# A change to a kernel

A Trainium2 kernel in Tile for eight cores. Each change is traced through the code before it is run; then its result is given, and at the end why.

## The inputs

From the reference program:

~~~python
kernel_name = 'mk_cond_seq_d1_seqx_r4_af4df1'
~~~

The reference program's inputs, by name, type and shape, before any split over the cores:

~~~text
x: bfloat16 [16, 256, 256]
cond_1024: bfloat16 [16, 256]
L0_cond_ln_g: bfloat16 [256]
L0_cond_ln_b: bfloat16 [256]
L0_cond_Wg: bfloat16 [256, 256]
L0_cond_bg: bfloat16 [256]
L0_cond_Wb: bfloat16 [256, 256]
L0_cond_bb: bfloat16 [256]
L0_cond_Wqkv: bfloat16 [768, 256]
L0_cond_bqkv: bfloat16 [768]
L0_cond_Wp: bfloat16 [256, 256]
L0_cond_bp: bfloat16 [256]
L0_cond_W1: bfloat16 [1024, 256]
L0_cond_b1: bfloat16 [1024]
L0_cond_W2: bfloat16 [256, 1024]
L0_cond_b2: bfloat16 [256]
~~~

## The kernel

This version passes the check below.

~~~python
from concourse import mybir
import concourse.bass as bass
from concourse.libnrt import (
    PhysicalAddress,
    get_dma_mask_from_physical,
    logical_to_physical_core_id,
)
AF = mybir.ActivationFunctionType
OP = mybir.AluOpType
ET = mybir.EngineType
BF = mybir.dt.bfloat16
F32 = mybir.dt.float32
PSUM = bass.MemoryType.PSUM
EPS = 1e-5
SHIFT = 64.0
H, HD = 16, 16
def input_shard_spec():
    ax = ("core_a", "core_b", "hbm")
    return {"x": (ax, None, None), "cond_1024": (ax, None)}
class Plan:
    LAT = {"PE": 0.20, "DVE": 0.14, "ACT": 0.16, "POOL": 0.16, "SP": 0.0}
    def __init__(self, slots):
        self.ops, self.slots = [], slots
    def op(self, eng, dur, prio, fn, deps=(), at=0.0, acq=None, rel=()):
        o = dict(eng=eng, dur=dur, prio=prio, fn=fn, deps=[d for d in deps if d], at=at, acq=acq, rel=list(rel), n=len(self.ops))
        self.ops.append(o)
        return o
    def run(self, heat, warm_at, heat_until):
        free = {e: 9.2 for e in self.LAT}
        avail = dict(self.slots)
        pending_rel = []
        todo, order, gaps = list(self.ops), [], []
        while todo:
            best = None
            for o in todo:
                if any("end" not in d for d in o["deps"]):
                    continue
                r = o["at"]
                for d in o["deps"]:
                    same = d["eng"] == o["eng"]
                    r = max(r, d["end"] + (0.0 if same and o["eng"] in ("PE", "SP") else self.LAT[d["eng"]]))
                if o["acq"]:
                    if avail[o["acq"]] == 0:
                        rel = [t for t, g in pending_rel if g == o["acq"]]
                        if not rel:
                            continue
                        r = max(r, min(rel))
                t = max(r, free[o["eng"]])
                o["r"], o["t"] = r, t
                if best is None or (t, o["prio"], o["n"]) < (best["t"], best["prio"], best["n"]):
                    best = o
            assert best is not None, [o["prio"] for o in todo]
            o = best
            if o["acq"]:
                if avail[o["acq"]]:
                    avail[o["acq"]] -= 1
                else:
                    pending_rel.remove(min(x for x in pending_rel if x[1] == o["acq"]))
            dur = o["dur"] * (1.63 if o["eng"] == "PE" and o["t"] < warm_at else 1.0)
            gap = o["t"] - free[o["eng"]]
            if o["eng"] == "PE" and gap > 0.1 and o["t"] < heat_until:
                n = max(1, int(round((1.0 if o["t"] < 11.5 else 0.85) * gap / (0.131 if o["t"] > warm_at else 0.213))))
                order.append((free["PE"], -1, heat(n)))
            o["end"] = o["t"] + dur
            free[o["eng"]] = o["end"]
            for tag in o["rel"]:
                pending_rel.append((o["end"] + 0.15, tag))
            for x in [x for x in pending_rel if x[0] <= o["t"]]:
                pending_rel.remove(x)
                avail[x[1]] += 1
            todo.remove(o)
            order.append((o["t"], o["n"], o["fn"]))
        order.sort(key=lambda x: (x[0], x[1]))
        return order
def kernel(tc, ins, outs):
    nc = tc.nc
    with (
        tc.tile_pool(name="const", bufs=1) as cp,
        tc.tile_pool(name="work", bufs=2) as wp,
        tc.tile_pool(name="pexp", bufs=4) as ep,
        tc.tile_pool(name="ps_s", bufs=2, space=PSUM) as ps_s,
        tc.tile_pool(name="ps_o", bufs=2, space=PSUM) as ps_o,
        tc.tile_pool(name="ps_m", bufs=2, space=PSUM) as ps_m,
        tc.manual_schedule(engines={ET.PE, ET.Activation, ET.DVE, ET.Pool, ET.SP}),
    ):
        body(tc, nc, ins, outs, cp, wp, ep, ps_s, ps_o, ps_m)
def body(tc, nc, ins, outs, cp, wp, ep, ps_s, ps_o, ps_m):
    out = outs[0]
    x = ins["x"]
    W = {k[8:]: v for k, v in ins.items() if k.startswith("L0_cond_")}
    V, G, P, S = nc.vector, nc.gpsimd, nc.tensor, nc.scalar
    pl = Plan({"s": 1, "O": 2, "m": 2})
    op = pl.op
    BASE = 8.7
    def sb(shape, dt, name):
        return cp.tile(shape, dt, name=name)
    xs = [sb([128, 2, 256], BF, f"xs{b}") for b in range(2)]
    wg = sb([128, 2, 256], BF, "wg")
    wb = sb([128, 2, 256], BF, "wb")
    wqkv = [sb([128, 3, 256], BF, f"wqkv{i}") for i in range(2)]
    wpr = sb([128, 2, 256], BF, "wpr")
    cond = sb([2, 256], BF, "cond")
    rows = sb([4, 256], BF, "rows")
    bqkv = sb([1, 768], BF, "bqkv")
    bpb = sb([128, 256], BF, "bpb")
    xb = [sb([128, 2, 256], BF, f"xb{b}") for b in range(2)]
    def ld_w(t, src):
        nc.sync.dma_start(out=t[:], in_=src.rearrange("(n p) d -> p n d", p=128))
    def ld_r(eng, i, n):
        eng.dma_start(out=rows[i : i + 1, :], in_=W[n][None, :])
    nc.sync.dma_start(out=xs[0][:], in_=x[0].rearrange("(p j) d -> p j d", p=128))
    ld_w(wg, W["Wg"])
    ld_w(wb, W["Wb"])
    nc.sync.dma_start(out=cond[:], in_=ins["cond_1024"][:, :])
    ld_w(wqkv[0], W["Wqkv"][0:384])
    ld_r(nc.sync, 3, "bb")
    ld_r(nc.sync, 1, "ln_b")
    nc.sync.dma_start(out=xs[1][:], in_=x[1].rearrange("(p j) d -> p j d", p=128))
    ld_w(wqkv[1], W["Wqkv"][384:768])
    ld_w(wpr, W["Wp"])
    nc.sync.dma_start(out=bpb[:], in_=W["bp"][None, :].broadcast_to([128, 256]))
    T_X0, T_WG, T_WB, T_COND, T_WQ0, T_ROWS, T_BQ, T_X1, T_WQ1, T_WP = 11.02, 11.45, 11.84, 11.86, 12.75, 13.0, 12.4, 13.7, 14.3, 17.5
    ident = sb([128, 128], BF, "ident")
    warm = sb([128, 256], BF, "warm")
    neghalf = sb([128, 2], F32, "neghalf")
    cmat = sb([128, 2, 2, 128], BF, "cmat")
    mcol = sb([128, 1], BF, "mcol")
    ones = sb([1, 128], BF, "ones")
    bq_pad = sb([1, 16, 32], BF, "bq_pad")
    bvr = sb([1, 256], BF, "bvr")
    wqT = sb([128, 2, 16, 32], BF, "wqT")
    wkT = sb([128, 2, 16, 32], BF, "wkT")
    wvT = sb([128, 2, 256], BF, "wvT")
    vaug = [sb([128, 2, 16, 17], BF, f"vaug{b}") for b in range(2)]
    kc = sb([128, 1], F32, "kc")
    V.memset(ident[:], 0.0)
    V.memset(warm[:], 0.0)
    V.memset(neghalf[:], -0.5)
    G.affine_select(
        out=ident[:], in_=ident[:], compare_op=OP.not_equal, fill=1.0, base=0,
        pattern=[[-1, 128]], channel_multiplier=1,
    )
    ld_r(G, 0, "ln_g")
    ld_r(G, 2, "bg")
    G.dma_start(out=bqkv[:], in_=W["bqkv"][None, :])
    V.memset(cmat[:], -1.0 / 256.0)
    V.memset(mcol[:], 1.0 / 256.0)
    V.memset(bq_pad[:], 0.0)
    for t in range(2):
        V.tensor_tensor(cmat[:, t, t, :], cmat[:, t, t, :], ident[:], op=OP.add)
    V.memset(bq_pad[0:1, :, 16:17], -SHIFT)
    V.memset(ones[:], 1.0)
    for b in range(2):
        V.memset(vaug[b][:, :, :, 16:17], 1.0)
    V.tensor_reduce(kc[:], ident[:].rearrange("p (i s) -> p s i", s=32)[:, 16, :], mybir.AxisListType.X, OP.add)
    zero = warm[:].rearrange("p (h s) -> p h s", s=16)
    for t in (wqT, wkT):
        for k in range(2):
            S.copy(t[:, k, :, 16:32], zero)
    pw = ps_s.tile([128, 2, 512], F32, name="pw", tag="s")
    hot = {"dst": pw[:, 0, 0:256]}
    def heat(n):
        def go():
            d = hot["dst"]
            if d is not None:
                for _ in range(n):
                    P.matmul(d, warm[:, 0:128], warm[:, 0 : d.shape[-1]], start=True, stop=True)
        return go
    T = {}
    def pt_(key, pool, shape, dt, tag):
        T[key] = pool.tile(shape, dt, name=key, tag=tag)
        return T[key]
    st = [sb([128, 2, 6], F32, f"st1{b}") for b in range(2)]
    mv = [sb([128, 2, 2], F32, f"mv1{b}") for b in range(2)]
    rs = [sb([128, 2], F32, f"rs1{b}") for b in range(2)]
    z = [sb([128, 2, 256], BF, f"z1{b}") for b in range(2)]
    zdep = [[], []]
    def ln1(b, prio, at):
        for j in range(2):
            def f1(j=j):
                V.bn_stats(st[b][:, j, :], xs[b][:, j, :])
            def f2(j=j):
                V.bn_aggr(mv[b][:, j, :], st[b][:, j, :])
            def f3(j=j):
                V.tensor_scalar(rs[b][:, j : j + 1], mv[b][:, j, 1:2], EPS, None, op0=OP.add)
            def f4(j=j):
                G.tensor_tensor(rs[b][:, j : j + 1], rs[b][:, j : j + 1], neghalf[:, 0:1], op=OP.pow)
            on_v = True
            def f5(j=j, eng=V if on_v else G):
                eng.tensor_scalar(z[b][:, j, :], xs[b][:, j, :], mv[b][:, j, 0:1], rs[b][:, j : j + 1], op0=OP.subtract, op1=OP.mult)
            a = op("DVE", 0.335, prio + j, f1, at=at[j])
            a = op("DVE", 0.075, prio + j - 1.5, f2, [a], at=15.2 if b else 0)
            a = op("DVE", 0.07, prio + j - 1.5, f3, [a])
            a = op("POOL", 0.505, prio + j, f4, [a])
            zdep[b].append(op("DVE" if on_v else "POOL", 0.256 if on_v else 1.19, prio + j - 1.5, f5, [a]))
    ln1(0, 2, (T_X0, T_X0))
    def transposes(dst, w, blocks, k):
        for n, i in enumerate(blocks):
            P.transpose(dst[:, k, 128 * n : 128 * n + 128], w[:, i, 128 * k : 128 * k + 128], ident[:])
    def wtrans(name, w, nb, prio, at, evs):
        def f(k):
            def go():
                if k == 0:
                    pt_(name, ps_m, [128, 2, 128 * nb], BF, "m")
                transposes(T[name], w, range(nb), k)
            return go
        a = op("PE", 0.066 * nb, prio, f(0), at=at, acq="m")
        a = op("PE", 0.066 * nb, prio, f(1), [a])
        r = []
        for n, (eng, dur, fn) in enumerate(evs):
            r.append(op(eng, dur, prio + 0.1 * n, (lambda fn=fn: fn(T[name])), [a] + r[-1:], rel=["m"] if n == len(evs) - 1 else []))
        return r
    wTg, wTb = sb([128, 2, 256], BF, "wTg"), sb([128, 2, 256], BF, "wTb")
    dg = wtrans("p_wg", wg, 2, 3, T_WG, [("ACT", 0.478, lambda p: S.copy(wTg[:], p[:]))])
    db = wtrans("p_wb", wb, 2, 4, T_WB, [("ACT", 0.478, lambda p: S.copy(wTb[:], p[:]))])
    def wq_half(i, prio, at, eng):
        e, d = (S.copy, 0.264) if eng == "ACT" else (V.tensor_copy, 0.331)
        hs = slice(8 * i, 8 * i + 8)
        def pv_(p, c):
            return p[:].rearrange("p k (h d c) -> p k h d c", h=8, c=3)[:, :, :, :, c]
        return wtrans(f"p_wqkv{i}", wqkv[i], 3, prio, at, [
            (eng, d, lambda p: e(wkT[:, :, hs, 0:16], pv_(p, 1))),
            (eng, d, lambda p: e(wqT[:, :, hs, 0:16], pv_(p, 0))),
            (eng, d, lambda p: e(wvT[:, :, 128 * i : 128 * i + 128].rearrange("p k (h d) -> p k h d", h=8), pv_(p, 2))),
        ])
    condT = sb([128, 2, 2], BF, "condT")
    cols = sb([128, 2, 4], F32, "cols")
    A = sb([128, 2, 2], F32, "A")
    B = sb([128, 2, 2], F32, "B")
    g_ = sb([128, 2, 2], F32, "g_")
    b_ = sb([128, 2, 2], F32, "b_")
    def f_pc():
        pc = pt_("pc", ps_o, [128, 2, 2], BF, "O")
        for c in range(2):
            P.transpose(pc[:, c, :], cond[:, 128 * c : 128 * c + 128], ident[0:2, 0:2])
    def f_pr():
        pr = pt_("pr", ps_o, [128, 2, 4], BF, "O")
        for c in range(2):
            P.transpose(pr[:, c, :], rows[:, 128 * c : 128 * c + 128], ident[0:4, 0:4])
    def f_pgb():
        pgb = pt_("pgb", ps_o, [128, 2, 2, 2], F32, "O")
        for i, wt in enumerate((wTg, wTb)):
            for c in range(2):
                for k in range(2):
                    P.matmul(pgb[:, i, c, :], wt[:, k, 128 * c : 128 * c + 128], condT[:, k, :], start=(k == 0), stop=(k == 1))
    def col(i):
        return cols[:, :, i : i + 1].broadcast_to([128, 2, 2])
    a = op("PE", 0.06, 5, f_pc, at=T_COND, acq="O")
    dc = op("DVE", 0.067, 2, lambda: V.tensor_copy(condT[:], T["pc"][:]), [a], rel=["O"])
    a = op("PE", 0.06, 5, f_pr, at=T_ROWS, acq="O")
    dr = op("DVE", 0.067, 2, lambda: V.tensor_copy(cols[:], T["pr"][:]), [a], rel=["O"])
    dgb = op("PE", 0.22, 6, f_pgb, [dc, dg[0], db[0]], acq="O")
    d1 = op("DVE", 0.073, 5, lambda: V.tensor_tensor(g_[:], T["pgb"][:, 0, :, :], col(2), op=OP.add), [dgb, dr])
    d2 = op("DVE", 0.073, 5.5, lambda: V.tensor_tensor(b_[:], T["pgb"][:, 1, :, :], col(3), op=OP.add), [dgb, dr, d1], rel=["O"])
    dA = op("DVE", 0.073, 5, lambda: V.tensor_tensor(A[:], g_[:], col(0), op=OP.mult), [d1])
    d3 = op("DVE", 0.073, 5, lambda: V.tensor_tensor(g_[:], g_[:], col(1), op=OP.mult), [dA])
    dB = op("DVE", 0.073, 5, lambda: V.tensor_tensor(B[:], g_[:], b_[:], op=OP.add), [d2, d3])
    dwq = [wq_half(0, 7, T_WQ0, "ACT"), wq_half(1, 16, T_WQ1, "ACT")]
    bqr = bqkv[:].rearrange("o (h d c) -> o h d c", h=H, c=3)
    bqc = sb([128, 4], F32, "bqc")
    bvc = sb([128, 2], F32, "bvc")
    def f_bqc():
        p = pt_("pbq", ps_o, [128, 6], F32, "O")
        for g in range(4):
            P.matmul(p[:, g : g + 1], bq_pad[:, 4 * g : 4 * g + 4, :], ones[:, 0:1], start=True, stop=True)
        for c in range(2):
            P.matmul(p[:, 4 + c : 5 + c], bvr[:, 128 * c : 128 * c + 128], ones[:, 0:1], start=True, stop=True)
    def f_bqe():
        V.tensor_copy(bqc[:], T["pbq"][:, 0:4])
        V.tensor_copy(bvc[:], T["pbq"][:, 4:6])
    a1 = op("POOL", 0.336, 6, lambda: G.tensor_copy(bq_pad[0:1, :, 0:16], bqr[:, :, :, 0]), at=T_BQ)
    a2 = op("POOL", 0.336, 7, lambda: G.tensor_copy(bvr[:].rearrange("o (h d) -> o h d", h=H), bqr[:, :, :, 2]), at=T_BQ)
    a = op("PE", 0.3, 11.5, f_bqc, [a1, a2], acq="O")
    dbq = op("DVE", 0.14, 9, f_bqe, [a], rel=["O"])
    for b in range(2):
        op("POOL", 1.2, 300, lambda b=b: G.tensor_tensor(xb[b][:], xs[b][:], bpb[:][:, None, :].broadcast_to([128, 2, 256]), op=OP.add), at=24.0)
    hc = [sb([128, 2, 256], BF, f"hc{b}") for b in range(2)]
    qT = [sb([128, 4, 256], BF, f"qT{b}") for b in range(2)]
    kT = [sb([128, 4, 256], BF, f"kT{b}") for b in range(2)]
    hf = [sb([128, 2], F32, f"hf{b}") for b in range(2)]
    hm = [sb([128, 2], BF, f"hm{b}") for b in range(2)]
    qb = [sb([128, 4], F32, f"qb{b}") for b in range(2)]
    vb = [sb([128, 2], F32, f"vb{b}") for b in range(2)]
    mz = sb([128, 2], F32, "mz")
    def h_all(b, prio):
        mtag, mpool = "O", ps_o
        def f_pm():
            pm = pt_(f"pm{b}", mpool, [128, 2], F32, mtag)
            for c in range(2):
                for t in range(2):
                    P.matmul(pm[:, c : c + 1], z[b][:, t, 128 * c : 128 * c + 128], mcol[:], start=(t == 0), stop=(t == 1))
        def f_z(c):
            def go():
                if c == 0:
                    if b == 0:
                        p = pt_("pz0", ps_s, [128, 2, 512], F32, "s")
                        T["pzv0"] = [p[:, 0, 0:256]]
                    else:
                        p = pt_("pz1", ps_m, [128, 2, 256], F32, "m")
                        T["pzv1"] = [p[:, i, :] for i in range(2)]
                elif b == 0:
                    T["pzv0"].append(pt_("pz0c", ps_m, [128, 256], F32, "m")[:])
                for t in range(2):
                    zt = z[b][:, t, 128 * c : 128 * c + 128]
                    if b == 0:
                        P.matmul(T["pzv0"][c], zt, cmat[:, t, :, :], start=(t == 0), stop=(t == 1))
                    else:
                        P.matmul(T["pzv1"][c][:, 128 * t : 128 * t + 128], zt, ident[:], start=True, stop=True)
            return go
        def f_hc(c):
            if b == 0:
                return lambda: V.tensor_scalar(hc[0][:, c, :], T["pzv0"][c], A[:, c, 0:1], None, op0=OP.mult)
            return lambda: V.tensor_scalar(hc[1][:, c, :], T["pzv1"][c], mz[:, c : c + 1], A[:, c, 1:2], op0=OP.subtract, op1=OP.mult)
        zc_ = 0.262 if b == 0 else 0.131
        am = op("PE", 0.11, prio - 0.1 if b else prio + 0.1, f_pm, zdep[b], acq=mtag)
        a0 = op("PE", zc_, prio, f_z(0), zdep[b], acq="s" if b == 0 else "m")
        a1 = op("PE", zc_, prio + 0.2, f_z(1), [a0], acq="m" if b == 0 else None)
        if b == 0:
            dh = [op("DVE", 0.392, prio, f_hc(0), [a0, dA])]
            dh.append(op("ACT", 0.358, prio, lambda: S.activation(hc[b][:, 1, :], T[f"pzv{b}"][1], AF.Copy, scale=A[:, 1, b : b + 1]), [a1, dA], rel=["m"]))
            am_ = am
        else:
            am_ = op("DVE", 0.067, prio - 1, lambda: V.tensor_copy(mz[:], T["pm1"][:]), [am])
            dh = [op("DVE", 0.45, prio, f_hc(0), [a1, dA, am_])]
            dh.append(op("DVE", 0.45, prio, f_hc(1), [a1, dA, am_], rel=["m"]))
        a = op("DVE", 0.071, prio - 1, lambda: V.tensor_tensor(hf[b][:], T[f"pm{b}"][:], A[:, :, b], op=OP.mult), [am_, dA], rel=[mtag])
        dm = op("DVE", 0.071, prio - 1, lambda: V.tensor_tensor(hm[b][:], hf[b][:], B[:, :, b], op=OP.add), [a, dB])
        return dh, dm
    def qbias(b, g0, ng, prio, dm, tag, pool):
        def f():
            p = pt_(f"pqb{b}{g0}", pool, [128, 4], F32, tag)
            for g in range(g0, g0 + ng):
                for k in range(2):
                    P.matmul(p[:, g : g + 1], wqT[:, k, 4 * g : 4 * g + 4, :], hm[b][:, k : k + 1], start=(k == 0), stop=(k == 1))
        a = op("PE", 0.055 * ng, prio, f, [dm] + [dwq[i][1] for i in range(2) if 2 * i < g0 + ng and 2 * i + 2 > g0], acq=tag)
        return op("DVE", 0.073, prio - 0.5, lambda: V.tensor_tensor(qb[b][:, g0 : g0 + ng], T[f"pqb{b}{g0}"][:, g0 : g0 + ng], bqc[:, g0 : g0 + ng], op=OP.add), [a, dbq], rel=[tag])
    def qk(b, which, g0, ng, prio, dh, dbias, act):
        wt, dst = (wqT, qT) if which == "q" else (wkT, kT)
        nm = f"p{which}{b}{g0}"
        inz = b == 0 and g0 == 0
        def f(g):
            def go():
                if g == 0 and inz:
                    T[nm] = T["pz0"][:, 1:2, 0:256] if which == "q" else pw[:, 1:2, 0:256]
                elif g == 0:
                    T[nm] = pt_(nm, ps_m, [128, ng, 256], F32, "m")[:]
                for k in range(2):
                    P.matmul(T[nm][:, g, :], wt[:, k, 4 * (g0 + g) : 4 * (g0 + g) + 4, :], hc[b][:, k, :], start=(k == 0), stop=(k == 1))
            return go
        w = dwq[g0 // 2][1 if which == "q" else 0]
        a = None
        for g in range(ng):
            a = op("PE", 0.262, prio, f(g), dh + [w, a], acq="m" if g == 0 and not inz else None)
        def ev():
            d, p = dst[b][:, g0 : g0 + ng, :], T[nm]
            if which == "q":
                V.tensor_tensor(d, p, qb[b][:, g0 : g0 + ng][:, :, None].broadcast_to([128, ng, 256]), op=OP.add)
            elif act:
                S.activation(d, p, AF.Identity, bias=kc[:])
            else:
                V.tensor_tensor(d, p, kc[:][:, :, None].broadcast_to([128, ng, 256]), op=OP.add)
        return op("ACT" if act else "DVE", 0.15 + 0.21 * ng if act else 0.07 + 0.267 * ng, prio - 0.4, ev, [a, dbias], rel=["s"] if inz else ["m"])
    def v_(b, c, prio, dh):
        nm = f"pv{b}{c}"
        def f():
            p = pt_(nm, ps_m, [128, 2, 128], F32, "m")
            for j in range(2):
                for k in range(2):
                    P.matmul(p[:, j, :], hc[b][:, k, 128 * j : 128 * j + 128], wvT[:, k, 128 * c : 128 * c + 128], start=(k == 0), stop=(k == 1))
        a = op("PE", 0.27, prio, f, dh + [dwq[c][2]], acq="m")
        return op("DVE", 0.331, prio - 0.4, lambda: V.tensor_copy(vaug[b][:, :, 8 * c : 8 * c + 8, 0:16], T[nm][:].rearrange("p j (h d) -> p j h d", d=HD)), [a], rel=["m"])
    def vbias(b, prio, dm):
        def f():
            tg, po = ("O", ps_o) if b == 0 else ("m", ps_m)
            p = pt_(f"pvb{b}", po, [128, 2], F32, tg)
            for c in range(2):
                for k in range(2):
                    P.matmul(p[:, c : c + 1], wvT[:, k, 128 * c : 128 * c + 128], hm[b][:, k : k + 1], start=(k == 0), stop=(k == 1))
        a = op("PE", 0.11, prio, f, [dm, dwq[0][2], dwq[1][2]], acq="O" if b == 0 else "m")
        return op("DVE", 0.073, prio - 0.4, lambda: V.tensor_tensor(vb[b][:], T[f"pvb{b}"][:], bvc[:], op=OP.add), [a, dbq], rel=["O" if b == 0 else "m"])
    units = []
    for hp in range(8):
        units.append((0, hp // 4, None, [(i, 0, 2 * hp + i, 0, 2) for i in range(2)]))
    for c in range(2):
        for j in range(2):
            for ip in range(2):
                units.append((1, c, j, [(i, 256 * gg, 8 * c + 4 * gg + 2 * ip + i, j, 1) for gg in range(2) for i in range(2)]))
    s_t, p_t, o_t = {}, {}, {}
    def scores(u):
        b, c, j, hs = units[u]
        s = s_t[u] = ps_s.tile([128, 2, 512], F32, name="s")
        if u == 0:
            o_tile((0, 0, None))
        for lo in range(0, len(hs), 2):
            for kt in range(2):
                for i, off, h, j0, nj in hs[lo : lo + 2]:
                    r, g, nq = 32 * (h % 4), h // 4, 128 * nj
                    P.matmul(
                        s[:, i, off + kt * nq : off + kt * nq + nq],
                        kT[b][r : r + 32, g, 128 * kt : 128 * kt + 128],
                        qT[b][r : r + 32, g, 128 * j0 : 128 * j0 + nq],
                        start=True, stop=True, tile_position=(r, 0),
                    )
    def expo(u):
        p = p_t[u] = ep.tile([128, 2, 512], BF, name="pe")
        S.activation(p[:], s_t[u][:], AF.Exp)
    def o_tile(key):
        if key not in o_t:
            o_t[key] = ps_o.tile([128, 512], F32, name="O", tag="O")
            hot["dst"] = o_t[key][:, 272:512]
    def oview(key):
        return o_t[key][:, 0:272].rearrange("p (j h d) -> p j h d", j=2, h=8)
    def okey(u):
        b, c, j, _ = units[u]
        return (b, c, j if b == 1 and c == 1 else None)
    def pv(u):
        b, c, j, hs = units[u]
        key = okey(u)
        o_tile(key)
        O, p = oview(key), p_t[u]
        for i, off, h, j0, nj in hs:
            for jj in range(nj):
                for kt in range(2):
                    o = off + kt * 128 * nj + 128 * jj
                    P.matmul(O[:, jj + (j0 if key[2] is None else 0), h % 8, :], p[:, i, o : o + 128], vaug[b][:, kt, h, :], start=(kt == 0), stop=(kt == 1))
        if u == 15:
            hot["dst"] = None
        elif okey(u + 1) != key:
            o_tile(okey(u + 1))
    aT, at_, rc_ = {}, {}, {}
    okf = sb([128, 2, 2, 2, 16], BF, "okf")
    onec = sb([128, 1], BF, "onec")
    fix = sb([128, 1026], BF, "fix")
    cnt = fix[0:1, 0:2].bitcast(mybir.dt.int32)
    FULL = 128 * 128
    okd = []
    V.memset(onec[:], 1.0)
    def flags(key, prio, dep):
        b, c, j = key
        js = slice(0, 2) if j is None else slice(j, j + 1)
        n = js.stop - js.start
        for i, (lim, cmp) in enumerate(((1e-30, OP.is_gt), (1e30, OP.is_lt))):
            def f(i=i, lim=lim, cmp=cmp):
                G.tensor_scalar(okf[:, i, b, js, 8 * c : 8 * c + 8], rc_[key][:, 0:n, :, 0], lim, None, op0=cmp)
            okd.append(op("POOL", 0.2, prio, f, [dep]))
    def count():
        def f1():
            pt_("pok", ps_m, [1, 128], F32, "m")
            P.matmul(T["pok"][:], onec[:], okf[:].rearrange("p i b j h -> p (i b j h)"), start=True, stop=True)
        def f2():
            with nc.allow_low_precision(reason="a count of 0/1 flags, at most 16384"):
                V.tensor_reduce(cnt, T["pok"][:], mybir.AxisListType.X, OP.add)
        a = op("PE", 0.05, 300, f1, okd, acq="m")
        return op("DVE", 0.2, 300, f2, [a], rel=["m"])
    def norm(key, prio, deps, dvb):
        b, c, j = key
        nj = 2 if j is None else 1
        def f1():
            if key == (1, 1, 1):
                hot["dst"] = ps_s.tile([128, 2, 512], F32, name="hot", tag="s")[:, 0, 0:256]
            rc = rc_[key] = wp.tile([128, 2, 8, 1], F32, name="rc", bufs=5)
            V.reciprocal(rc[:, 0:nj], oview(key)[:, 0:nj, :, 16:17])
        def f2():
            at = at_[key] = wp.tile([128, 2, 8, 16], BF, name="at")
            V.tensor_tensor(at[:, 0:nj], oview(key)[:, 0:nj, :, 0:16], rc_[key][:, 0:nj].broadcast_to([128, nj, 8, 16]), op=OP.mult)
        def f3():
            pt = pt_(f"pt{key}".replace("(", "").replace(")", "").replace(", ", "_"), ps_m, [128, 2, 128], BF, "m")
            T[("pt", key)] = pt
            for jj in range(nj):
                P.transpose(pt[:, jj, :], at_[key][:, jj].rearrange("p h d -> p (h d)"), ident[:])
        def f4():
            a = aT[key] = wp.tile([128, 2, 128], BF, name="aT", bufs=4)
            V.tensor_scalar(a[:, 0:nj, :], T[("pt", key)][:, 0:nj, :], vb[b][:, c : c + 1], None, op0=OP.add)
        a = op("DVE", 0.11 + 0.03 * nj, prio, f1, deps)
        flags(key, prio, a)
        a = op("DVE", 0.07 + 0.133 * nj, prio - 0.5, f2, [a], rel=["O"])
        a = op("PE", 0.066 * nj, prio, f3, [a], acq="m")
        return op("DVE", 0.13 + 0.064 * nj, prio - 0.5, f4, [a, dvb], rel=["m"])
    wpT = sb([128, 2, 256], BF, "wpT")
    AB = sb([128, 2, 2, 2], BF, "AB")
    ABt = sb([8, 128], BF, "ABt")
    ABr = sb([128, 2, 2, 256], BF, "ABr")
    ab_dram = nc.dram_tensor("ab_rows", [8, 128], BF)
    res = [sb([128, 512], BF, "res0"), sb([128, 256], BF, "res1"), sb([128, 256], BF, "res2")]
    def tail(b, j, prio, d0, d1, dwp, dab, r):
        nm = f"h1{b}{j}"
        last = (b, j) == (1, 1)
        tag = "s" if last else "m"
        t = {}
        def f_pre():
            h1 = pt_(nm, ps_s if last else ps_m, [128, 256], F32, "s" if last else "m")
            P.matmul(h1[:], ident[:], xb[b][:, j, :], start=True, stop=False)
        def f_mm(c):
            key, jj = ((b, c, None), j) if b == 0 or c == 0 else ((b, c, j), 0)
            return lambda: P.matmul(T[nm][:], aT[key][:, jj, :], wpT[:, c, :], start=False, stop=(c == 1))
        def f1():
            t["st"] = wp.tile([128, 6], F32, name="st2")
            V.bn_stats(t["st"][:], T[nm][:])
        def f2():
            t["mv"] = wp.tile([128, 2], F32, name="mv2")
            V.bn_aggr(t["mv"][:], t["st"][:])
        def f3():
            t["rs"] = wp.tile([128, 1], F32, name="rs2")
            V.tensor_scalar(t["rs"][:], t["mv"][:, 1:2], EPS, None, op0=OP.add)
        def f4():
            G.tensor_tensor(t["rs"][:], t["rs"][:], neghalf[:, 0:1], op=OP.pow)
        def f5():
            t["u"] = wp.tile([128, 256], F32, name="u")
            V.scalar_tensor_tensor(t["u"][:], T[nm][:], t["mv"][:, 0:1], ABr[:, b, 0, :], op0=OP.subtract, op1=OP.mult)
        def f6():
            t["v"] = wp.tile([128, 256], F32, name="v")
            V.tensor_tensor(t["v"][:], T[nm][:], ABr[:, b, 1, :], op=OP.add)
        def f7():
            V.scalar_tensor_tensor(r, t["u"][:], t["rs"][:, 0:1], t["v"][:], op0=OP.mult, op1=OP.add)
        a = op("PE", 0.131, prio, f_pre, [d0, dwp] + ([d1] if not last else [e_op[14]]), acq=tag)
        a = op("PE", 0.131, prio, f_mm(0), [a, d0])
        a = op("PE", 0.131, prio, f_mm(1), [a, d1])
        a1 = op("DVE", 0.331, prio, f1, [a])
        a2 = op("DVE", 0.075, prio - 0.5, f2, [a1])
        a3 = op("DVE", 0.07, prio - 0.5, f3, [a2])
        a4 = op("POOL", 0.505, prio, f4, [a3])
        a5 = op("DVE", 0.396, prio + 0.1, f5, [a2, a3, dab])
        a6 = op("DVE", 0.335, prio + 0.2, f6, [a5], rel=[tag])
        return op("DVE", 0.396, prio, f7, [a4, a6])
    dh0, dm0 = h_all(0, 10)
    s_op, e_op, v_op = {}, {}, {}
    qd, kd, vd = {}, {}, {}
    kd[0, 0] = qk(0, "k", 0, 1, 12, dh0, None, True)
    dqb00 = qbias(0, 0, 2, 11, dm0, "O", ps_o)
    qd[0, 0] = qk(0, "q", 0, 1, 13, dh0, dqb00, False)
    kd[0, 1] = qk(0, "k", 1, 1, 86, dh0, None, False)
    qd[0, 1] = qk(0, "q", 1, 1, 87, dh0, dqb00, False)
    vd[0, 0] = v_(0, 0, 99, dh0)
    dqb02 = qbias(0, 2, 2, 98, dm0, "O", ps_o)
    q2 = qk(0, "q", 2, 2, 109, dh0, dqb02, False)
    k2 = qk(0, "k", 2, 2, 110, dh0, None, True)
    qd[0, 2] = qd[0, 3] = q2
    kd[0, 2] = kd[0, 3] = k2
    vd[0, 1] = v_(0, 1, 128, dh0)
    ln1(1, 95, (13.6, 15.9))
    dh1, dm1 = h_all(1, 111)
    dqb1 = qbias(1, 0, 4, 112, dm1, "O", ps_o)
    qd[1, 0] = qd[1, 1] = qk(1, "q", 0, 2, 140, dh1, dqb1, False)
    kd[1, 0] = kd[1, 1] = qk(1, "k", 0, 2, 145, dh1, None, True)
    vd[1, 0] = v_(1, 0, 166, dh1)
    qd[1, 2] = qd[1, 3] = qk(1, "q", 2, 2, 172, dh1, dqb1, False)
    kd[1, 2] = kd[1, 3] = qk(1, "k", 2, 2, 176, dh1, None, False)
    vd[1, 1] = v_(1, 1, 200, dh1)
    dvb = [vbias(0, 100.5, dm0), vbias(1, 195, dm1)]
    dwp = wtrans("p_wp", wpr, 2, 17, T_WP, [("DVE", 0.331, lambda p: V.tensor_scalar(wpT[:], p[:], 1.0 / 16.0, None, op0=OP.mult))])[0]
    def f_ab1():
        for i, t in enumerate((A, B)):
            G.tensor_copy(AB[:, :, i, :].rearrange("p b c -> p c b"), t[:])
    def f_ab2():
        p = pt_("pab", ps_o, [8, 128], BF, "O")
        P.transpose(p[:], AB[:].rearrange("p b i c -> p (b i c)"), ident[:])
    def f_ab3():
        V.tensor_copy(ABt[:], T["pab"][:])
    def f_ab4():
        nc.sync.dma_start(out=ab_dram[:, :], in_=ABt[:])
        nc.sync.dma_start(out=ABr[:].rearrange("p b i d -> p (b i d)"), in_=ab_dram[:, :].rearrange("a b -> (a b)")[None, :].broadcast_to([128, 1024]))
    a = op("POOL", 0.25, 130, f_ab1, [dA, dB], at=17.0)
    a = op("PE", 0.07, 99.5, f_ab2, [a], acq="O")
    a = op("DVE", 0.131, 99.6, f_ab3, [a], rel=["O"])
    dab = op("SP", 5.0, 0, f_ab4, [a])
    for u in range(16):
        b, c, j, hs = units[u]
        gs = sorted({h // 4 for _, _, h, _, _ in hs})
        s_op[u] = op("PE", 0.33, 85 + 10 * u, lambda u=u: scores(u), [qd[b, g] for g in gs] + [kd[b, g] for g in gs], acq="s")
        e_op[u] = op("ACT", 0.904, 85 + 10 * u, lambda u=u: expo(u), [s_op[u]], rel=["s"])
        first = all(okey(w) != okey(u) for w in range(u))
        v_op[u] = op("PE", 0.22, 104 + 10 * u, lambda u=u: pv(u), [e_op[u], vd[b, c], v_op.get(u - 1)], acq="O" if first else None)
    gfix = sb([128, 8, 1026], BF, "gfix")
    gath = [sb([128, 8, 512], BF, "ga0"), sb([128, 8, 256], BF, "ga1"), sb([128, 8, 256], BF, "ga2")]
    ov = out.rearrange("(r b) (p j) d -> b j p r d", b=2, p=128)
    dst = [out.rearrange("(r b) (p j) d -> b p r (j d)", b=2, p=128)[0], ov[1, 0], ov[1, 1]]
    n00 = norm((0, 0, None), 145, [v_op[3]], dvb[0])
    n01 = norm((0, 1, None), 183, [v_op[7]], dvb[0])
    r00 = tail(0, 0, 196, n00, n01, dwp, dab, res[0][:, 0:256])
    r01 = tail(0, 1, 206, n00, n01, dwp, dab, res[0][:, 256:512])
    n10 = norm((1, 0, None), 222, [v_op[11]], dvb[1])
    n110 = norm((1, 1, 0), 240, [v_op[13]], dvb[1])
    r10 = tail(1, 0, 242, n10, n110, dwp, dab, res[1][:])
    n111 = norm((1, 1, 1), 250, [v_op[15]], dvb[1])
    r11 = tail(1, 1, 252, n10, n111, dwp, dab, res[2][:])
    with tc.collective(replica_groups=[list(range(8))], shared_outs=[g[:] for g in gath] + [gfix[:]], sems=4) as cc:
        def arms():
            for arm in tc.SwitchCoreId([ET.Pool, ET.SP], n=128):
                rank = arm.logical % 8
                base = arm.logical - rank
                phys = [logical_to_physical_core_id(base + r, arm.node_id_4) for r in range(8)]
                pas = [PhysicalAddress.from_phys(p) for p in phys]
                yield rank, pas[0], [get_dma_mask_from_physical(p, phys[0]) for p in phys]
        def send(sem, dst, src, rank, pa, masks):
            cc.remote_dma(dst, src, remote_sem=cc.sems[sem], pid=pa.pnc, routing_id=pa.rid, dma_engine_mask=masks[rank])
        def ship(u):
            for rank, pa, masks in arms():
                if rank != 0:
                    send(u, gath[u][:, rank, :], res[u][:], rank, pa, masks)
                else:
                    if u == 0:
                        cc.wait_entry_barrier(synchronizes=[g[:] for g in gath] + [gfix[:]])
                    nc.sync.dma_start(out=dst[u][:, 0, :], in_=res[u][:])
                    cc.wait_inc(cc.sems[u], sum(m.bit_count() for m in masks[1:]), acquire=[gath[u][:]])
                    nc.sync.dma_start(out=dst[u][:, 1:8, :], in_=gath[u][:, 1:8, :])
        def slow():
            for b in range(2):
                for j in range(2):
                    qs = slice(128 * j, 128 * j + 128)
                    mx = wp.tile([128, 16], F32, name="f_mx")
                    mn = wp.tile([128, 4, 128], BF, name="f_mn")
                    V.memset(mn[:], 0.0)
                    for hp in range(8):
                        sc = ps_m.tile([128, 2, 256], F32, name="f_sc", tag="m")
                        for i in range(2):
                            h = 2 * hp + i
                            r, g = 32 * (h % 4), h // 4
                            P.matmul(sc[:, i, :], qT[b][r : r + 32, g, qs], kT[b][r : r + 32, g, :], start=True, stop=True, tile_position=(r, 0))
                        V.tensor_reduce(mx[:, 2 * hp : 2 * hp + 2], sc[:], mybir.AxisListType.X, OP.max)
                    V.tensor_scalar(mn[:].rearrange("p g (i s) -> p (g i) s", s=32)[:, :, 16], mx[:], -1.0, None, op0=OP.mult)
                    tp = ps_m.tile([128, 4, 128], BF, name="f_tp", tag="m")
                    for g in range(4):
                        P.transpose(tp[:, g, :], mn[:, g, :], ident[:])
                    V.tensor_tensor(qT[b][:, :, qs], qT[b][:, :, qs], tp[:], op=OP.add)
            for b in range(2):
                ft = wp.tile([128, 2, 2, 128], BF, name="f_aT")
                for c in range(2):
                    o = ps_m.tile([128, 512], F32, name="f_o", tag="m")[:, 0:272].rearrange("p (j h d) -> p j h d", j=2, h=8)
                    for h in range(8 * c, 8 * c + 8):
                        r, g = 32 * (h % 4), h // 4
                        sc = ps_m.tile([128, 2, 256], F32, name="f_sc", tag="m")
                        for t in range(2):
                            P.matmul(sc[:, t, :], kT[b][r : r + 32, g, 128 * t : 128 * t + 128], qT[b][r : r + 32, g, :], start=True, stop=True, tile_position=(r, 0))
                        p = wp.tile([128, 2, 256], BF, name="f_p")
                        S.activation(p[:], sc[:], AF.Exp)
                        for j in range(2):
                            for t in range(2):
                                P.matmul(o[:, j, h % 8, :], p[:, t, 128 * j : 128 * j + 128], vaug[b][:, t, h, :], start=(t == 0), stop=(t == 1))
                    rc = wp.tile([128, 2, 8, 1], F32, name="f_rc")
                    V.reciprocal(rc[:], o[:, :, :, 16:17])
                    at = wp.tile([128, 2, 8, 16], BF, name="f_at")
                    V.tensor_tensor(at[:], o[:, :, :, 0:16], rc[:].broadcast_to([128, 2, 8, 16]), op=OP.mult)
                    tp = ps_m.tile([128, 2, 128], BF, name="f_t", tag="m")
                    for j in range(2):
                        P.transpose(tp[:, j, :], at[:, j].rearrange("p h d -> p (h d)"), ident[:])
                    V.tensor_scalar(ft[:, c], tp[:], vb[b][:, c : c + 1], None, op0=OP.add)
                for j in range(2):
                    h1 = ps_m.tile([128, 256], F32, name="f_h", tag="m")
                    P.matmul(h1[:], ident[:], xb[b][:, j, :], start=True, stop=False)
                    for c in range(2):
                        P.matmul(h1[:], ft[:, c, j, :], wpT[:, c, :], start=False, stop=(c == 1))
                    fs = wp.tile([128, 6], F32, name="f_st")
                    V.bn_stats(fs[:], h1[:])
                    fm = wp.tile([128, 2], F32, name="f_mv")
                    V.bn_aggr(fm[:], fs[:])
                    fr = wp.tile([128, 1], F32, name="f_rs")
                    V.tensor_scalar(fr[:], fm[:, 1:2], EPS, None, op0=OP.add)
                    G.tensor_tensor(fr[:], fr[:], neghalf[:, 0:1], op=OP.pow)
                    fu = wp.tile([128, 256], F32, name="f_u")
                    V.scalar_tensor_tensor(fu[:], h1[:], fm[:, 0:1], ABr[:, b, 0, :], op0=OP.subtract, op1=OP.mult)
                    fv = wp.tile([128, 256], F32, name="f_v")
                    V.tensor_tensor(fv[:], h1[:], ABr[:, b, 1, :], op=OP.add)
                    V.scalar_tensor_tensor(fix[:, 2 + 512 * b + 256 * j : 258 + 512 * b + 256 * j], fu[:], fr[:, 0:1], fv[:], op0=OP.mult, op1=OP.add)
        def fixed(src, r):
            for b in range(2):
                nc.sync.dma_start(out=out[2 * r + b].rearrange("(p j) d -> p (j d)", p=128), in_=src[:, 2 + 512 * b : 514 + 512 * b])
        def finish():
            rv = nc.values_load(cnt, engines=[ET.PE, ET.Activation, ET.DVE, ET.Pool, ET.SP], min_val=0, max_val=FULL)
            with tc.If(rv < FULL) as unsafe:
                slow()
                for rank, pa, masks in arms():
                    if rank != 0:
                        send(3, gfix[:, rank, :], fix[:], rank, pa, masks)
                    else:
                        fixed(fix, 0)
            with unsafe.Else():
                for rank, pa, masks in arms():
                    if rank != 0:
                        send(3, gfix[0:16, rank, 0:2], fix[0:16, 0:2], rank, pa, masks)
            for rank, pa, masks in arms():
                if rank == 0:
                    cc.wait_inc(cc.sems[3], sum(m.bit_count() for m in masks[1:]), acquire=[gfix[:]])
                    _, rvs = nc.values_load_multi_w_load_instructions(gfix[0:1, 1:8, 0:2].bitcast(mybir.dt.int32), engines=[ET.SP], min_val=0, max_val=FULL)
                    total = rvs[0]
                    for v in rvs[1:]:
                        total = total + v
                    with tc.If(total < 7 * FULL):
                        for r in range(1, 8):
                            with tc.If(rvs[r - 1] < FULL):
                                fixed(gfix[:, r], r)
        for u, dep in enumerate((r01, r10, r11)):
            op("POOL", 0.1, 1000, lambda u=u: ship(u), [dep])
        count()
        V.memset(fix[:, 0:2], 0.0)
        order = pl.run(heat, 13.65, 1e9)
        for t, n, fn in order:
            fn()
        finish()
~~~

## The check

Each version is built for the chip and then run in the instruction-level simulator with its race detector on. The run must end, and the outputs must be finite and agree with the reference within bounds. A version can fail by a data race, a semaphore race, a deadlock, NaN or inf, wrong values, a read of memory that it has not written, or a refusal by the build. The simulator fills memory that was never written with NaN and refuses most reads of bytes that still belong to an earlier tile. Tile gives a tile its slot at its first write; tiles of one tag take their slots in the order in which the code first writes them, while other ready work may be reordered; a deadlock over slots is found when the kernel is built.

## Change 1, to the kernel above

~~~diff
--- before.py
+++ after.py
@@ -439,7 +439,7 @@
         b, c, j = key
         js = slice(0, 2) if j is None else slice(j, j + 1)
         n = js.stop - js.start
-        for i, (lim, cmp) in enumerate(((1e-30, OP.is_gt), (1e30, OP.is_lt))):
+        for i, (lim, cmp) in enumerate(((3e10, OP.is_gt), (1e30, OP.is_lt))):
             def f(i=i, lim=lim, cmp=cmp):
                 G.tensor_scalar(okf[:, i, b, js, 8 * c : 8 * c + 8], rc_[key][:, 0:n, :, 0], lim, None, op0=cmp)
             okd.append(op("POOL", 0.2, prio, f, [dep]))
~~~

### Trace

1. The diff has one hunk, in `flags`: the first pair of the loop goes from `(1e-30, OP.is_gt)` to `(3e10, OP.is_gt)`. It touches the values in `okf[:, 0, ...]`, hence `cnt`, hence the choice between `slow()` and the Else arm in `finish`. Tiles, tags, PSUM banks, semaphores, shapes and instruction count are untouched.

2. Is the new operand legal? `G.tensor_scalar(okf[...], rc_[key][:, 0:n, :, 0], lim, None, op0=cmp)` reads an fp32 SBUF tile and writes bf16 in SBUF, with an immediate. 3e10 is an ordinary fp32 number, and GpSimd touches no PSUM here. The instruction differs only in its immediate.

3. What is `rc`? `bq_pad[0:1, :, 16:17]` holds -64, and `kc` is 1 on partitions with p % 32 == 16. Each score is therefore q·k - 64. `vaug[..., 16:17]` is 1, so O column 16 is the sum of 256 exponentials, and `rc` is its reciprocal. With scores near zero the sum is 256 × 1.6e-28 = 4.1e-26, and rc is about 2.4e25. This lies above 3e10 and below 1e30.

4. When does the new limit fail? rc > 3e10 needs a sum below 3.3e-11, so the log-sum-exp of the raw scores must stay below 64 - 24.1 = 39.9. The old limit allowed 64 + 69 = 133. The scores carry no 1/sqrt(16) factor in the code. The scale of the drawn weights is left out with `setup_float32`, so whether a row crosses 39.9 cannot be settled here. Both outcomes need tracing.

5. No row crosses: `okf` has 2·2·2·16 = 128 columns on 128 partitions, all 1. The matmul with `onec` and the reduction give 16384 = `FULL`, and `rv < FULL` is false. The Else arm sends `fix[0:16, 0:2]`, which `V.memset(fix[:, 0:2], 0.0)` covers. The result is that of the version before.

6. Some row crosses: `rv < FULL` and `slow()` runs. The first loop takes `mx` from scores that include -64 and adds -mx to row 16 of `qT`. For raw maximum m, row 16 becomes -64 - (m - 64) = -m, within bf16 rounding. That rounding is common to numerator and denominator, so it cancels in the softmax. Values stay finite.

7. Does `slow()` read only written bytes? `qT`, `kT`, `vaug`, `vb`, `xb`, `wpT` and `ABr` are const tiles filled by the ordered operations. `fix` columns 2 + 512b + 256j run from 2 to 1026 over four trips: 2, 258, 514, 770. With columns 0:2 the whole tile is written before `send(3, gfix[:, rank, :], fix[:], ...)`.

8. Slots in `slow()`: tag "m" has two. `o` stays live for eight heads in one, while `f_sc` reuses the other after each `S.activation`. `f_t` takes that other slot at the end. The build sees both branches before and after the change, so this schedule is unaltered.

9. Can row tiles collide? In the first loop `sc` is [128, 2, 256] fp32, exactly 2 KiB, one bank. Trip hp=0 writes i=0 with r=0 and i=1 with r=32; trip hp=7 uses r=64 and r=96. These are two row tiles into one bank. The Trainium skill's PSUM page says different row tiles may not access the same bank at once and that software must order them. Both matmuls sit on the PE queue with nothing between. This hazard is real on the chip if `slow()` runs. The printed lines do not show whether the simulator flags it. The fast `scores` puts i in separate banks.

10. Receiver: rank 0 waits on `cc.sems[3]` for the same mask counts from either arm. It copies `gfix[:, r]` only where `rvs[r - 1] < FULL`, and such a sender sent its full tile. Ranks may mix arms without changing the count. The later writes to `out` follow the gathers on the same sync queue, with Tile tracking the overlap.

11. The change only widens the condition for the recomputing branch, which gives the same mathematics. The riskiest new access is the pair of row-tile matmuls of step 9, reached only if some log-sum-exp passes 39.9. Wrong values close on step 6. A pass is forecast, with a bank conflict as the remaining risk.

Verdict before the run: it passes the check (chance of passing: 75 in 100).

### Result

The version failed with a data race.

~~~text
concourse.bass_interp.WorkerRaceCondition: Worker process crashed during simulation: 5 (exit code 1)
Worker 5 raised bass_rust.PsumBankConflict: PSUM bank conflict (core 4): PE WRITE(f_sc_1412) and the earlier PE WRITE(f_sc_1412) both use PSUM bank 6, partitions 0-31, and nothing orders them: the earlier instruction is PE instruction #816 and engine PE is only synchronized with PE instructions through #814. PSUM collision: two Tensor Engine matmuls from different row tiles (stationary operands at SBUF partitions 0 and 32, tiling mode 32x128) write the same PSUM bank quadrant (partitions 0-127 and 0-127) without ordering. The PE array runs different row tiles of one tiling mode concurrently; o [cut]
Prior Instruction I-1413 :  PE Matmult wait:S[DVE_88]>=99 out=[dt.float32@f_sc_1412_set:[[512, 128], [1, 256]]] in=[dt.bfloat16@kT0_198_set:[[1024, 32], [1, 256]], dt.bfloat16@qT0_196_set:[[1024, 32], [1, 128]]] start_tensor_calc=True stop_tensor_calc=True tile_size=(32, 128) tile_position=(0, 0) ldweights=False  layer=timed_kernel
Current Instruction I-1414 :  PE Matmult out=[dt.float32@f_sc_1412_set+256:[[512, 128], [1, 256]]] in=[dt.bfloat16@kT0_198_set+32768:[[1024, 32], [1, 256]], dt.bfloat16@qT0_196_set+32768:[[1024, 32], [1, 128]]] start_tensor_calc=True stop_tensor_calc=True tile_size=(32, 128) tile_position=(32, 0) ldweights=False  update:S[PE_88]+=2 layer=timed_kernel
Prior Instruction Traceback:
File "kernel.py", line 86, in kernel
body(tc, nc, ins, outs, cp, wp, ep, ps_s, ps_o, ps_m)
File "kernel.py", line 698, in body
finish()
File "kernel.py", line 670, in finish
slow()
File "kernel.py", line 618, in slow
P.matmul(sc[:, i, :], qT[b][r : r + 32, g, qs], kT[b][r : r + 32, g, :]
~~~

## Trying a fix

Step 9 found this fault: I-1413 and I-1414 are its i=0 and i=1 matmuls at rows 0 and 32, writing f_sc_1412 in bank 6. Each head needs its own PSUM tile, hence its own bank, and its own reduction, which orders reuse of that bank.

~~~diff
--- before.py
+++ after.py
@@ -612,10 +612,10 @@
                     V.memset(mn[:], 0.0)
                     for hp in range(8):
-                        sc = ps_m.tile([128, 2, 256], F32, name="f_sc", tag="m")
                         for i in range(2):
                             h = 2 * hp + i
                             r, g = 32 * (h % 4), h // 4
-                            P.matmul(sc[:, i, :], qT[b][r : r + 32, g, qs], kT[b][r : r + 32, g, :], start=True, stop=True, tile_position=(r, 0))
-                        V.tensor_reduce(mx[:, 2 * hp : 2 * hp + 2], sc[:], mybir.AxisListType.X, OP.max)
+                            sc = ps_m.tile([128, 256], F32, name="f_sc", tag="m")
+                            P.matmul(sc[:], qT[b][r : r + 32, g, qs], kT[b][r : r + 32, g, :], start=True, stop=True, tile_position=(r, 0))
+                            V.tensor_reduce(mx[:, h : h + 1], sc[:], mybir.AxisListType.X, OP.max)
                     V.tensor_scalar(mn[:].rearrange("p g (i s) -> p (g i) s", s=32)[:, :, 16], mx[:], -1.0, None, op0=OP.mult)
                     tp = ps_m.tile([128, 4, 128], BF, name="f_tp", tag="m")
~~~

Two neighbouring heads now write different banks. A third head reuses a bank only after the reduction that read the earlier matmul, so no two row tiles can overlap in one bank. Tag m keeps two slots and all sixteen columns of mx are written. The second loop of slow() uses one row tile per f_sc tile already. The main risk is a fault later in the branch, or in the exchange after it, that the conflict hid. Chance of passing: 82 in 100.

The patched version passed the check.

The run confirms that `slow()`, with a PSUM tile and a reduction for each head, passes the simulator's check; no chip ran it. The patch cures the fault and keeps the 3e10 limit. The two slots of tag "m" now hold two heads of the first loop, where they held four, and there are sixteen reductions for each b and j instead of eight. The printed code shows no other place to mend.

## Why change 1 failed

The deciding rule is that two TensorE writes from different row tiles may not use one PSUM bank at the same time; it stands in the message and on the Trainium skill's PSUM page. Queue order alone does not supply the separation, and Tile adds no more between two TensorE accesses to one tile.

Before the change the same pair was in the kernel and passed. The limit of 1e-30 kept the check's inputs out of `slow()`, so the pair was built but not run. On silicon it would be at fault whenever the branch runs: the PSUM page reports error 1004 for such writes at four or more fp32 columns, and here there are 256.

The trace in hindsight. Step 9 found the exact pair, bank and row tiles, and step 4 gave the right threshold; step 11 then went wrong by calling the collision a "remaining risk" and forecasting a pass. Two things were weighed too lightly. The race detector was treated as perhaps blind to this pair, although the check announces a race detector and the PSUM rule is explicit. And the change's sole effect is to send more inputs into `slow()`: one reciprocal not above 3e10 suffices, in any of the 128 rows of 4 batch-by-half tiles, 16 heads and 8 cores, since `tc.If` tests `rv < FULL`. The input scale is not printed, so entry could not be settled from the code; the unscaled q·k and `SHIFT = 64.0` made it plausible.

Step 9's remark that `scores` uses separate banks for i holds: `s` is [128, 2, 512] fp32, 2 KiB per i. Step 8, on slots, is also right. In `slow()`'s first loop r=64 and r=96 repeated the same fault at odd hp, as step 9 says for hp=7; the patched version mends both pairs with the one edit. The pass also bears out steps 6 and 7: with 3e10 kept, the recomputed values agree with the reference within bounds.

To carry over. When a change widens the condition of a rarely run branch, check that branch as newly executed code: in particular, whether matmuls with different `tile_position` rows write one PSUM bank with nothing but queue order between them.
